# A change to a kernel

A Trainium2 kernel in raw Bass. Each change is traced through the code before it is run; then its result is given, and at the end why.

## The inputs

From the reference program:

~~~python
kernel_name = 'mk_adaln_d1_jaxref_r8_2d99ca'
_drawn_inputs = setup_inputs
def setup_inputs(seed: int=0):
    np.random.seed(seed)
    _w = jnp.asarray
    def _L0_attn_setup():
        import jax, jax.numpy as jnp
        import numpy as np
        B, S, D = (2, 256, 128)
        H = 16
        DK = 128
        DV = 128
        EPS = 1e-05
        key = jax.random.key(seed)
        k1, k2, k3, k4 = jax.random.split(key, 4)
        x = jax.random.normal(k1, (B, S, D), dtype=jnp.float32)
        Wq = jax.random.normal(k2, (DK, D), dtype=jnp.float32) * 0.02
        Wk = jax.random.normal(k3, (DK, D), dtype=jnp.float32) * 0.02
        Wv = jax.random.normal(k4, (DV, D), dtype=jnp.float32) * 0.02
        return {'x': x, 'Wq': Wq, 'Wk': Wk, 'Wv': Wv}
    _L0_attn_in = _L0_attn_setup()
    def _L0_ffn_setup():
        import jax, jax.numpy as jnp
        import numpy as np
        B, S, D, H, E, K = (2, 256, 128, 256, 8, 2)
        key = jax.random.key(seed)
        ks = jax.random.split(key, 8)
        s_in = 1.0 / np.sqrt(D)
        s_hid = 1.0 / np.sqrt(H)
        return {'x': jax.random.normal(ks[0], (B, S, D), dtype=jnp.float32), 'w1': jax.random.normal(ks[1], (E, D, H), dtype=jnp.float32) * s_in, 'b1': jax.random.normal(ks[2], (E, H), dtype=jnp.float32) * 0.01, 'w2': jax.random.normal(ks[3], (E, D, H), dtype=jnp.float32) * s_in, 'b2': jax.random.normal(ks[4], (E, H), dtype=jnp.float32) * 0.01, 'w3': jax.random.normal(ks[5], (E, H, D), dtype=jnp.float32) * s_hid, 'b3': jax.random.normal(ks[6], (E, D), dtype=jnp.float32) * 0.01, 'gate_w': jax.random.normal(ks[7], (D, E), dtype=jnp.float32) * s_in}
    _L0_ffn_in = _L0_ffn_setup()
    _L0_c = _w((lambda *s: np.random.randn(*s).astype(np.float32) * 0.05)(16, 128))
    _L0_wmod = _w((lambda *s: np.random.randn(*s).astype(np.float32) * 0.05)(128, 6 * 128) * 128 ** (-0.5))
    _d = {'L0_attn_x': _L0_attn_in['x'], 'L0_attn_Wq': _L0_attn_in['Wq'], 'L0_attn_Wk': _L0_attn_in['Wk'], 'L0_attn_Wv': _L0_attn_in['Wv'], 'L0_ffn_w1': _L0_ffn_in['w1'], 'L0_ffn_b1': _L0_ffn_in['b1'], 'L0_ffn_w2': _L0_ffn_in['w2'], 'L0_ffn_b2': _L0_ffn_in['b2'], 'L0_ffn_w3': _L0_ffn_in['w3'], 'L0_ffn_b3': _L0_ffn_in['b3'], 'L0_ffn_gate_w': _L0_ffn_in['gate_w'], 'L0_c': _L0_c, 'L0_wmod': _L0_wmod}
    _x0 = _d['L0_attn_x']
    _d['L0_attn_x'] = jax.random.normal(jax.random.fold_in(jax.random.key(seed), 1), (16, 512, 128), dtype=_x0.dtype)
    del _x0
    return _d
def setup_inputs(seed=0):
    import zlib
    import numpy as np
    out = dict(_drawn_inputs(seed))
    spreads = {}
    factors = {'L0_attn_Wq': 8.0,
     'L0_attn_Wk': 8.0,
     'L0_attn_Wv': 8.0,
     'L0_ffn_b1': 50.381,
     'L0_ffn_b2': 53.035,
     'L0_ffn_b3': 30.673}
    for name, (base, spread) in spreads.items():
        noise = np.random.default_rng([zlib.crc32(name.encode()), seed]).standard_normal(out[name].shape)
        drawn = base * np.exp(spread * noise) if base else spread * noise
        out[name] = jnp.asarray(drawn.astype(out[name].dtype))
    for name, factor in factors.items():
        out[name] = (out[name] * factor).astype(out[name].dtype)
    return out
~~~

## The kernel

This version passes the check below. Parts that the changes do not touch are left out, as marked.

~~~python
from contextlib import ExitStack
import numpy as np
import concourse.bass as bass
from concourse import mybir
F32 = mybir.dt.float32
BF16 = mybir.dt.bfloat16
F32R = mybir.dt.float32r
U32 = mybir.dt.uint32
I32 = mybir.dt.int32
ALU = mybir.AluOpType
ACT = mybir.ActivationFunctionType
AX_X = mybir.AxisListType.X
P = 128
NB, S, D = 16, 512, 128
HEADS, DK = 16, 8
G = D // DK
TOK = S // HEADS
PARTS = 3
SPREAD = 3
Q_SLOTS = ((0, 0, 0, 2), (1, 0, 1, 2), (2, 0, 0, 1), (2, 1, 0, 1))
K_SLOTS = ((0, 0, 0, 2), (1, 0, 0, 1), (1, 1, 0, 1), (2, 0, 1, 2))
ROWS = 6 * DK
HALF = 64
N8 = HEADS // 2
# ... lines 25 to 29 left out
PAIR = 2 * TOK
MCOLS = 32
BUFS = 3
TT = S // P
E, HID = 8, 256
HC = HID // P
EPS = 1e-5
BLK = 512
BT = BLK // P
MARKS = (6, 13, NB)
# ... lines 40 to 44 left out
SPARE = E * CAP
LEVELS = len(MARKS)
WIDE = D + 2
AT_W, AT_TOKEN = D, D + 1
IDLE_TOKEN = 2 * NB * S
IDLE = 16
IDLE_STEP = 2 * 2 * TT
# ... lines 52 to 60 left out
WCOPY = 4
# ... lines 62 to 64 left out
DMA = 16
FRONT = ("x_turn", "q", "k", "v")
def misc_uses(b):
# ... lines 68 to 75 left out
    if b == NB:
        uses = [u for u in uses if u[1] not in ("z_turn", "max_rows") or u[2] == b - 1]
        uses += [(2, "count", 0, 0), (3, "count", 1, 0)]
    return sorted(u for u in uses if 0 <= u[2] < NB)
def misc_table():
# ... lines 81 to 83 left out
    order += [
        ("z_turn", 14, 0), ("mean", 15, 0), ("var", 15, 0), ("h_turn", 14, 0), ("z_turn", 15, 0), ("logits", 14, 0),
        ("pos", 14, 0), ("h_turn", 15, 0), ("logits", 15, 0), ("pos", 15, 0), ("count", 2, 0),
# ... lines 87 to 95 left out
def head(group, h):
    return h % 2, 2 * group + h // 2
def build(nc, x, wqT, wkT, wvT, w1, b1T, w2, b2T, w3, b3, gate_w, cT, wmod, out):
    ctx = ExitStack()
    with ctx:
        def sb(name, shape, dt=F32):
            return ctx.enter_context(nc.sbuf_tensor(name, shape, dt))
        def sem(name):
            return ctx.enter_context(nc.semaphore(name))
        def dram(name, shape, dt=F32):
            return nc.dram_tensor(name, shape, dt, kind="Internal").ap()
        q_dram = dram("q_dram", [2, PARTS, DK, HEADS, G, TOK], BF16)
        k_dram = dram("k_dram", [2, PARTS, DK, HEADS, G, TOK], BF16)
# ... lines 109 to 121 left out
        before = sb("before", [P, P])
# ... lines 123 to 132 left out
        c_sb = sb("c_sb", [P, NB])
        c_silu = sb("c_silu", [P, NB])
        mod = sb("mod", [P, 6, NB])
        mod_abs = sb("mod_abs", [P, 2, NB])
        mod_sign = sb("mod_sign", [P, 2, NB])
# ... lines 138 to 144 stand in the diff
        x_shift = sb("x_shift", [P, NB * TT])
        neg_max = sb("neg_max", [P, 2, 2, MCOLS // 2])
        max_rest = sb("max_rest", [P, 2, MCOLS // 2])
        max_parts = sb("max_parts", [P, 2, PARTS, MCOLS // 2], BF16)
        max_rows = sb("max_rows", [PARTS * MCOLS, P], BF16)
# ... lines 150 to 176 left out
        rows = sb("rows", [P, 2, 2, TT, WIDE])
# ... lines 178 to 219 left out
        Qt, Kt = [], []
        with ExitStack() as attention:
            def pair(i):
                Qt.append(attention.enter_context(nc.sbuf_tensor(f"Qt{i}", [P, N8, S], BF16)))
                Kt.append(attention.enter_context(nc.sbuf_tensor(f"Kt{i}", [P, N8, S], BF16)))
            pair(0)
            Vt = attention.enter_context(nc.sbuf_tensor("Vt", [P, 2, HEADS * 4, 2 * DK], F32))
            v_land = attention.enter_context(nc.sbuf_tensor("v_land", [P, HEADS * 4, DK], F32))
# ... lines 228 to 236 left out
            q_parts = attention.enter_context(nc.sbuf_tensor("q_parts", [P, PARTS, S], BF16))
            k_parts = attention.enter_context(nc.sbuf_tensor("k_parts", [P, PARTS, S], BF16))
            for i in range(1, BUFS):
                pair(i)
        x_first = [t[:].rearrange("p n q -> p (n q)").bitcast(F32).rearrange("p (b t c) -> p b t c", t=TT, c=D)
                   for t in (Qt[1], Kt[1], Qt[2], Kt[2])]
# ... lines 243 to 274 left out
        s_clear = sem("s_clear")
        s_clear_odd = sem("s_clear_odd")
# ... lines 277 to 282 left out
        s_mod_stored = sem("s_mod_stored")
        s_bias_in = sem("s_bias_in")
        s_w3b = sem("s_w3b")
        s_misc_full = sem("s_misc_full")
        s_misc_read = sem("s_misc_read")
        s_x_in = sem("s_x_in")
# ... lines 289 to 294 stand in the diff
        s_x_norm = sem("s_x_norm")
        s_x_scaled = sem("s_x_scaled")
        s_h_stored = sem("s_h_stored")
        s_split_q = [sem(f"s_split_q{i}") for i in range(4)]
        s_split_k = [sem(f"s_split_k{i}") for i in range(4)]
        s_q_stored = sem("s_q_stored")
        s_k_stored = sem("s_k_stored")
        s_v_stored = sem("s_v_stored")
        s_q_landed = [sem(f"s_q_landed{i}") for i in range(2)]
        s_k_landed = [sem(f"s_k_landed{i}") for i in range(2)]
# ... lines 305 to 393 left out
        def has(b, first, last):
            return not isinstance(b, int) or first <= b <= last
# ... lines 396 to 411 left out
        def split(eng, src, rest, parts, done, k):
            eng.tensor_copy(parts[:, 0], src).then_inc(done[0], 1)
            eng.wait_ge(done[0], k + 1)
            eng.tensor_tensor(rest, src, parts[:, 0], ALU.subtract).then_inc(done[1], 1)
# ... lines 416 to 418 left out
            eng.tensor_tensor(parts[:, 2], rest, parts[:, 1], ALU.subtract).then_inc(done[3], 1)
        def set_ones(eng, buf, done):
            for first in (32, HALF + 32):
                eng.memset(Kt[buf][first:first + 32].rearrange("p n q -> p (n q)").bitcast(I32), TWO_ONES)\
                    .then_inc(done, 1)
        @block.sync
        def _(sp):
# ... lines 426 to 428 left out
            for dst, src in (
                (wq_sb[:], wqT), (wk_sb[:], wkT), (wv_sb[:], wvT), (gw_sb[:], gate_w),
            ):
                sp.dma_start(dst, src).then_inc(s_w, DMA)
# ... lines 433 to 436 left out
            def x_load(b):
                wait_apart(sp, s_x_norm, TT * b)
                sp.dma_start(x_in[:], x[b].rearrange("(t p) c -> p t c", p=P)).then_inc(s_x_in, DMA)
            def front_store(b, what):
                if what == "x_turn":
                    wait_apart(sp, s_misc_read, misc_index("x_turn", b) + 1)
                    sp.dma_start(h_dram[b], hT[:]).then_inc(s_h_stored, DMA)
                if what == "q":
                    sp.wait_ge(s_split_q[3], b + 1)
                    if b >= 2:
                        sp.wait_ge(s_q_landed[b % 2], b // 2 * LOADS * DMA)
                    for i in range(PARTS):
                        sp.dma_start(q_dram[b % 2, i].rearrange("d n g s -> g d n s"),
                                     q_parts[:, i].rearrange("c (n s) -> c n s", s=TOK)).then_inc(s_q_stored, DMA)
                if what == "k":
                    sp.wait_ge(s_split_k[3], b + 1)
                    if b >= 2:
                        sp.wait_ge(s_k_landed[b % 2], b // 2 * LOADS * DMA)
                    for i in range(PARTS):
                        sp.dma_start(k_dram[b % 2, i].rearrange("d n g s -> g d n s"),
                                     k_parts[:, i].rearrange("c (n s) -> c n s", s=TOK)).then_inc(s_k_stored, DMA)
                if what == "v":
                    sp.wait_ge(s_misc_read, misc_index("v", b) + 1)
                    sp.wait_ge(s_v_loaded, b * 4 * DMA)
                    sp.dma_start(v_dram.rearrange("(t p) c -> p t c", p=P), v_f[:]).then_inc(s_v_stored, DMA)
            def q_load(b):
                buf = b % BUFS
# ... lines 464 to 470 stand in the diff
                        row = HALF * a + group + SPREAD * DK * i
                        rows = slice(row, row + SPREAD * DK * count - group, SPREAD)
                        sp.dma_start(Qt[buf][rows].rearrange("r n q -> r (n q)"),
                                     q_dram[b % 2, part:part + count, :, N8 * a:N8 * a + N8]
                                     .rearrange("i d n g s -> (i d) (n g s)")).then_inc(s_q_landed[b % 2], DMA)
            def k_load(b):
# ... lines 477 to 484 stand in the diff
                for group, i, part, count in K_SLOTS:
                    for a in range(2):
                        row = HALF * a + group + SPREAD * DK * i
                        rows = slice(row, row + SPREAD * DK * count - group, SPREAD)
                        sp.dma_start(Kt[buf][rows].rearrange("r n q -> r (n q)"),
                                     k_dram[b % 2, part:part + count, :, N8 * a:N8 * a + N8]
                                     .rearrange("i d n g s -> (i d) (n g s)")).then_inc(s_k_landed[b % 2], DMA)
            def v_load(b):
# ... lines 493 to 495 left out
                for g in range(4):
                    sp.dma_start(
                        v_land[32 * g:32 * g + TOK].rearrange("p (n i) d -> p n (i d)", n=HEADS),
                        v_dram.rearrange("(n p) (g w) -> g p n w", p=TOK, g=4)[g]).then_inc(s_v_loaded, DMA)
            def back_load(b, par):
# ... lines 501 to 506 left out
                for a in range(2):
                    for i in range(2):
                        row = 32 * (a + 2 * i)
                        sp.dma_start(den[HALF * a:HALF * a + HALF, TOK * i:TOK * i + TOK],
                                     o_dram[par, row + DK].rearrange("j (g s) -> j g s", s=TOK))\
                            .then_inc(s_den, DMA)
                for a in range(2):
                    for i in range(2):
                        row = 32 * (a + 2 * i)
                        sp.dma_start(num[:, 2 * a + i],
                                     o_dram[par, row:row + DK].rearrange("d j (g s) -> g d j s", s=TOK))\
# ... lines 518 to 521 left out
            def inv_load(b, par):
                sp.wait_ge(s_inv_stored, (b + 1) * DMA)
                sp.dma_start(den_inv[:], inv_dram[par].rearrange("(g o) s -> g o s", o=1).broadcast_to([G, DK, S]))\
# ... lines 525 to 532 left out
            def mod_load(f):
                if f >= 2:
                    sp.wait_ge(s_h_row, 2 * (f - 1))
                elif f == 0:
# ... lines 537 to 539 left out
            def idle_fill(k):
                sp.wait_ge(s_idle_row, k + 2)
                first = SPARE + IDLE_STEP * P * k
                sp.dma_start(rows_dram[first:first + IDLE_STEP * P].rearrange("(p j) c -> p (j c)", p=P),
                             rows[:].rearrange("p f k t c -> p (f k t c)")).then_inc(s_idle_filled, DMA)
            def idle_store():
                sp.wait_ge(s_table, IDLE_KNOWN)
                for e in range(E):
                    at = sp.value_load(idle_at[0:1, e:e + 1], min_val=0, max_val=SPARE)
                    idle = SPARE + e * BLK
                    sp.dma_start(rows_dram[bass.ds(at, BLK)], rows_dram[idle:idle + BLK]).then_inc(s_idle, DMA)
            def group_ready(g):
                for par in range(2):
                    count = sum(1 for f in range(MARKS[1 + g]) if f % 2 == par)
                    sp.wait_ge(s_scattered[par], 2 * TT * count * DMA)
# ... lines 555 to 557 left out
            def row_load(n):
# ... lines 559 to 561 left out
                at = sp.value_load(block_at[g][0:1, i:i + 1], min_val=0, max_val=SPARE + (IDLE - 1) * BLK)
                if n >= RING:
                    scattered(sp, n - RING)
                sp.dma_start(row_in[n % RING][:].rearrange("p t c -> p (t c)"),
                             rows_dram[bass.ds(at, BLK)].rearrange("(p t) c -> p (t c)", t=BT))\
                    .then_inc(s_row_in[n % RING], DMA)
            def attention_over():
# ... lines 569 to 577 left out
                sp.wait_ge(s_split_q[3], NB)
                sp.wait_ge(s_split_k[3], NB)
                sp.wait_ge(s_q_stored, NB * PARTS * DMA)
                sp.wait_ge(s_k_stored, NB * PARTS * DMA)
# ... lines 582 to 599 left out
            def stage(b, par):
                if b == 0:
                    q_load(1)
                    k_load(1)
                    x_load(3)
                if has(b, 1, NB - 4):
                    x_load(b + 3)
# ... lines 607 to 614 left out
                if has(b, 1, NB - 2):
                    q_load(b + 1)
                    k_load(b + 1)
# ... lines 618 to 625 left out
                if has(b, 0, NB - 3):
                    front_store(b + 2, "x_turn")
                    front_store(b + 2, "q")
                    front_store(b + 2, "k")
                if has(b, 0, NB - 2):
                    v_load(b + 1)
                if has(b, 0, NB - 3):
                    front_store(b + 2, "v")
# ... lines 634 to 639 left out
            def expert_load():
                for k, src in enumerate((w1, w2)):
                    sp.dma_start(w12_parts[:, :, 1, HID * k:HID * (k + 1)].bitcast(F32), src.rearrange("e i h -> i e h"))\
                        .then_inc(s_expert_w, DMA)
                for c in range(HC):
                    sp.dma_start(w3b_all[:, :, c * D:(c + 1) * D], w3[:, c * P:(c + 1) * P].rearrange("e p d -> p e d"))\
                        .then_inc(s_expert_w, DMA)
                for k, src in enumerate((b1T, b2T)):
                    sp.dma_start(bias_sb[:, HC * k:HC * k + HC], src.rearrange("(c p) e -> p c e", p=P))\
# ... lines 649 to 660 stand in the diff
            v_load(0)
            front_store(1, "q")
            front_store(1, "k")
            front_store(1, "v")
            sp.wait_ge(s_mod_rows, 1)
# ... lines 666 to 706 left out
        def _(pool):
# ... lines 708 to 734 left out
            def split_q(b):
                wait_apart(pool, s_misc_read, misc_index("q", b) + 1)
                if later(b):
                    wait_apart(pool, s_q_stored, b * PARTS * DMA)
                split(pool, q_f[:], q_rest[:], q_parts, s_split_q, b)
            def split_k(b):
                wait_apart(pool, s_misc_read, misc_index("k", b) + 1)
                if later(b):
                    wait_apart(pool, s_k_stored, b * PARTS * DMA)
                split(pool, k_f[:], k_rest[:], k_parts, s_split_k, b)
# ... lines 745 to 750 left out
            def relay_v(b, par):
                wait_apart(pool, s_v_loaded, (b + 1) * 4 * DMA)
                if later(b, 2):
                    wait_apart(pool, s_pv, (b - 1) * QUADS)
                pool.tensor_copy(Vt[:, par, :, 0:DK], v_land[:]).then_inc(s_v_relaid, 1)
            def x_power(first, last):
# ... lines 757 to 762 stand in the diff
            def f_move(f):
                pool.tensor_scalar(f_mean_neg[:], f_mv[:, :, 0], -1.0, None, ALU.mult).then_inc(s_f_neg, 1)
                pool.wait_ge(s_f_neg, f + 1)
                pool.wait_ge(s_f_rstd, f + 1)
                if f:
                    pool.wait_ge(s_f_norm, TT * f)
                pool.tensor_tensor(f_shift[:], f_mean_neg[:], f_rstd[:], ALU.mult).then_inc(s_f_shift, 1)
            def y_move(b):
# ... lines 771 to 773 left out
                pool.tensor_tensor(y_scale[:], mod[:, 2, b:b + 1], y_rstd[:], ALU.mult).then_inc(s_y_scale, 1)
                pool.tensor_scalar(y_mean_neg[:], y_mean[:], -1.0, None, ALU.mult).then_inc(s_y_neg, 1)
                pool.wait_ge(s_y_scale, b + 1)
                pool.wait_ge(s_y_neg, b + 1)
                pool.tensor_tensor(y_shift[:], y_mean_neg[:], y_scale[:], ALU.mult).then_inc(s_y_shift, 1)
            def gap(f):
# ... lines 780 to 782 left out
                pool.tensor_tensor(top_gap[:], top[:, :, 0], top[:, :, 1], ALU.subtract).then_inc(s_gap, 1)
            def gap_one(f):
# ... lines 785 to 787 left out
                pool.tensor_scalar(gap_sum[:], gap_exp[:], 1.0, None, ALU.add).then_inc(s_score, 1)
            def second_score(f):
                pool.wait_ge(s_score, 3 * f + 2)
                pool.tensor_tensor(score[:, 1], gap_exp[:], score[:, 0], ALU.mult).then_inc(s_score, 1)
            def places(f):
                pool.wait_ge(s_misc_read, misc_index("pos", f) + 1)
                pool.tensor_tensor(placed[:], pick[:], pos[:].unsqueeze(1).broadcast_to([P, 2, TT, E]), ALU.mult)\
# ... lines 795 to 798 left out
                pool.tensor_tensor(sums[0][:], placed[:, :, :, 0:4], placed[:, :, :, 4:8], ALU.add).then_inc(s_sums, 1)
                pool.wait_ge(s_sums, 2 * f + 1)
                pool.tensor_tensor(sums[1][:], sums[0][:, :, :, 0:2], sums[0][:, :, :, 2:4], ALU.add).then_inc(s_sums, 1)
                pool.wait_ge(s_sums, 2 * f + 2)
                pool.tensor_tensor(slot_f[:].unsqueeze(3), sums[1][:, :, :, 0:1], sums[1][:, :, :, 1:2], ALU.add)\
                    .then_inc(s_slot_f, 1)
            def x_rows(b):
                at = slice(TT * b, TT * b + TT)
# ... lines 807 to 809 left out
                pool.tensor_tensor(x_norm[:], x_in[:], x_rstd[:, at].unsqueeze(2).broadcast_to([P, TT, D]), ALU.mult)\
                    .then_inc(s_x_scaled, 1)
                pool.wait_ge(s_x_scaled, b - 2)
                pool.tensor_tensor(x_norm[:], x_norm[:], x_shift[:, at].unsqueeze(2).broadcast_to([P, TT, D]), ALU.add)\
# ... lines 814 to 817 left out
            def y_normal(b):
# ... lines 819 to 821 left out
                pool.tensor_tensor(y_scale[:], mod[:, 2, b:b + 1], y_rstd[:], ALU.mult).then_inc(s_y_scale, 1)
# ... lines 823 to 825 left out
                pool.tensor_scalar(z[:], y[:], y_mean[:], y_scale[:], ALU.subtract, ALU.mult).then_inc(s_z, 1)
            def add_h(b):
                pool.wait_ge(s_back, (b + 1) * 6 * DMA)
                for a in range(2):
                    half = slice(S // 2 * a, S // 2 * (a + 1))
                    pool.tensor_tensor(attn[:, half].rearrange("p (j i s) -> p j i s", j=4, i=2),
                                       num[:, 2 * a:2 * a + 2].rearrange("p i (j s) -> p j i s", s=TOK),
                                       den_inv[:, half].rearrange("p (j i s) -> p j i s", j=4, i=2), ALU.mult)\
# ... lines 834 to 837 left out
                pool.tensor_tensor(y[:], attn[:], h_back[:], ALU.add).then_inc(s_y, 1)
# ... lines 839 to 841 left out
            def front_rows(f):
# ... lines 843 to 845 left out
                pool.tensor_tensor(f_scaled[:], f_norm[:], mod_all[:, par, 1].unsqueeze(1).broadcast_to([P, TT, D]),
                                   ALU.mult).then_inc(s_f_scaled, 1)
# ... lines 848 to 852 left out
                for k in range(2):
                    pool.tensor_tensor(rows[:, par, k, :, 0:D], f_scaled[:],
                                       mod_all[:, par, 0].unsqueeze(1).broadcast_to([P, TT, D]), ALU.add)\
                        .then_inc(s_h_row, 1)
                tokens(f)
            def tokens(f):
                if f >= NB - 2:
                    pool.wait_ge(s_scattered[f % 2], 2 * TT * (f // 2) * DMA)
                for k in range(2):
                    pool.iota(rows[:, f % 2, k, :, AT_TOKEN].bitcast(I32), [[2 * P, TT]], base=2 * S * f + k,
                              channel_multiplier=2).then_inc(s_token, 1)
            def idle_rows(k):
# ... lines 865 to 867 left out
                pool.iota(rows[:].rearrange("p f k t c -> p (f k t) c")[:, :, AT_TOKEN].bitcast(I32), [[1, IDLE_STEP]],
                          base=IDLE_TOKEN + IDLE_STEP * P * k, channel_multiplier=IDLE_STEP).then_inc(s_idle_row, 1)
            def front_hits(f):
# ... lines 871 to 874 left out
                pool.tensor_tensor(hits[:], pick[:, 0], pick[:, 1], ALU.add).then_inc(s_hits, 1)
# ... lines 876 to 880 left out
                for t in range(1, TT + 1):
                    pool.wait_ge(s_ahead, (TT + 1) * f + t)
                    to = ahead[:, par, t] if t < TT else in_all[:, mark_of(f)]
                    pool.tensor_tensor(to, ahead[:, par, t - 1], hits[:, t - 1], ALU.add).then_inc(s_ahead, 1)
                pool.wait_ge(s_ahead, (TT + 1) * (f + 1))
            def front_slots(f):
# ... lines 887 to 892 left out
                pool.tensor_copy(rows[:, par, :, :, AT_W], score[:]).then_inc(s_w_col, 1)
# ... lines 894 to 897 left out
            def scatter(f, k):
                for t in range(TT):
                    pool.indirect_dma_start(rows_dram, bass.IndirectOffsetOnAxis(ap=slot[:, k, t:t + 1], axis=0),
                                            rows[:, f % 2, k, t], None).then_inc(s_scattered[f % 2], DMA)
# ... lines 902 to 952 left out
            set_ones(pool, 0, s_clear)
            pool.wait_ge(s_clear, 3)
            x_power(1, 2)
            x_power(2, 3)
            split_q(1)
            split_k(1)
# ... lines 959 to 968 stand in the diff
                pool.wait_ge(s_y_row, n + 1)
                for t in range(BT):
                    pool.indirect_dma_start(y2_dram,
                                            bass.IndirectOffsetOnAxis(
                                                ap=row_in[n % RING][:, t, AT_TOKEN:AT_TOKEN + 1].bitcast(U32), axis=0),
# ... lines 974 to 986 left out
        def _(dve):
# ... lines 988 to 992 left out
            def modulation():
# ... lines 994 to 997 left out
                link(dve.tensor_scalar(scales, scales, 1.0, None, ALU.add))
                link(dve.tensor_scalar(mod_sign[:], gates, 0.0, 2.0, ALU.is_ge, ALU.mult))
                link(dve.tensor_scalar(mod_sign[:], mod_sign[:], 1.0, None, ALU.subtract))
                link(dve.tensor_tensor(mod_abs[:], mod_sign[:], gates, ALU.mult))
                link(dve.tensor_scalar(mod_abs[:], mod_abs[:], 0.25, None, ALU.max))
                dve.tensor_tensor(gates, mod_sign[:], mod_abs[:], ALU.mult).then_inc(s_mod, 1)
# ... lines 1004 to 1010 left out
            def root(out, src, n, done):
                guess, t = root_i[:, 0:n], root_t[:, 0:n]
                root_put(dve.tensor_copy(t, src.bitcast(I32)))
                root_put(dve.tensor_scalar(guess, t, -0.5, float(ROOT_GUESS), ALU.mult, ALU.add))
                for i in range(ROOT_STEPS):
                    at = out if i else guess.bitcast(F32)
                    root_put(dve.tensor_tensor(t, at, at, ALU.mult))
                    root_put(dve.scalar_tensor_tensor(t, src, -0.5, t, ALU.mult, ALU.mult))
                    last = dve.scalar_tensor_tensor(out, t, 1.5, at, ALU.add, ALU.mult)
# ... lines 1020 to 1022 left out
            def aggregate(st, mv, k, s_st, s_mv):
                wait_apart(dve, s_st, TT * (k + 1))
                for t in range(TT):
                    dve.bn_aggr(mv[:, t], st[:, t]).then_inc(s_mv, 1)
            def front_stats(b):
                if b == 0:
# ... lines 1029 to 1043 stand in the diff
                dve.tensor_scalar(x_ve[:, at], x_mv[:, at, 1], EPS, None, ALU.add).then_inc(s_x_ve, 1)
            def front_shift(first, last):
                at = slice(TT * first, TT * last)
                dve.wait_ge(s_x_rstd, x_group(first) + 1)
                dve.scalar_tensor_tensor(x_shift[:, at], x_mv[:, at, 0], -1.0, x_rstd[:, at], ALU.mult, ALU.mult)\
                    .then_inc(s_x_shift, 1)
# ... lines 1050 to 1065 left out
            def front_hits(f):
# ... lines 1067 to 1070 left out
                dve.tensor_tensor(hits[:], pick[:, 0], pick[:, 1], ALU.add).then_inc(s_hits, 1)
# ... lines 1072 to 1076 left out
                for t in range(1, TT + 1):
                    dve.wait_ge(s_ahead, (TT + 1) * f + t)
                    to = ahead[:, par, t] if t < TT else in_all[:, mark_of(f)]
                    dve.tensor_tensor(to, ahead[:, par, t - 1], hits[:, t - 1], ALU.add).then_inc(s_ahead, 1)
                dve.wait_ge(s_ahead, (TT + 1) * (f + 1))
            def end_stats(b):
                dve.wait_ge(s_y, b + 1)
                dve.bn_stats(y_stats[:], y[:]).then_inc(s_y_stats, 1)
                wait_apart(dve, s_y_stats, b + 1)
                dve.bn_aggr(y_mv[:], y_stats[:]).then_inc(s_y_mv, 1)
            def end_mean(b):
# ... lines 1088 to 1092 left out
                dve.tensor_tensor(y_dev[:], y_mv[:, 0:1], y_mean[:], ALU.subtract).then_inc(s_y_dev, 1)
            def end_square(b):
                dve.wait_ge(s_y_dev, b + 1)
                dve.scalar_tensor_tensor(y_sq[:], y_dev[:], y_dev[:], y_mv[:, 1:2], ALU.mult, ALU.add).then_inc(s_y_sq, 1)
            def end_var(b):
                dve.wait_ge(s_misc_full, misc_index("var", b) + 1)
                dve.tensor_scalar(y_ve[:], misc[:, 0:1], EPS, None, ALU.add).then_inc(s_misc_read, 1)
# ... lines 1100 to 1102 left out
            def end_shift(b):
# ... lines 1104 to 1106 left out
                dve.tensor_tensor(y_scale[:], mod[:, 2, bass.ds(b, 1)], y_rstd[:], ALU.mult).then_inc(s_y_scale, 1)
                dve.wait_ge(s_y_scale, b + 1)
                dve.scalar_tensor_tensor(y_shift[:], y_mean[:], -1.0, y_scale[:], ALU.mult, ALU.mult)\
                    .then_inc(s_y_shift, 1)
            def end_x2(b):
# ... lines 1112 to 1116 left out
                dve.tensor_tensor(x2_out[:].rearrange("p t c -> p (t c)"), misc[:],
                                  x_back[:].rearrange("p t c -> p (t c)"), ALU.add).then_inc(s_misc_read, 1)
            def front_x2(f, tiles):
                dve.wait_ge(s_misc_read, misc_index("z_turn", f) + 1)
                for t in tiles:
                    dve.bn_stats(f_stats[:, t], x2_out[:, t]).then_inc(s_f_stats, 1)
            def front_sums(f):
# ... lines 1124 to 1126 left out
                if f >= NB - 2:
                    dve.wait_ge(s_f_mv, TT * (f + 1))
                    dve.tensor_scalar(f_ve[:], f_mv[:, :, 1], EPS, None, ALU.add).then_inc(s_f_ve, 1)
                    dve.wait_ge(s_f_ve, f + 1)
                    root(f_rstd[:], f_ve[:], TT, s_f_rstd)
            def front_rows(f):
# ... lines 1133 to 1135 left out
                dve.tensor_tensor(f_scaled[:], f_norm[:], mod_all[:, par, 1].unsqueeze(1).broadcast_to([P, TT, D]),
                                  ALU.mult).then_inc(s_f_scaled, 1)
                dve.wait_ge(s_f_scaled, f + 1)
                dve.wait_ge(s_scattered[par], 2 * TT * (f // 2) * DMA)
                dve.tensor_tensor(rows[:, par, 0, :, 0:D], f_scaled[:],
                                  mod_all[:, par, 0].unsqueeze(1).broadcast_to([P, TT, D]), ALU.add).then_inc(s_h_row, 1)
            def front_shift2(f):
                dve.wait_ge(s_f_rstd, f + 1)
                dve.scalar_tensor_tensor(f_shift[:], f_mv[:, :, 0], -1.0, f_rstd[:], ALU.mult, ALU.mult).then_inc(s_f_shift, 1)
# ... lines 1145 to 1152 left out
            def front_tied(f):
                dve.wait_ge(s_top, TT * (f + 1))
                if f >= NB - 2:
                    dve.wait_ge(s_gap_exp, f)
                    dve.tensor_tensor(top_gap[:], top[:, :, 0], top[:, :, 1], ALU.subtract).then_inc(s_gap, 1)
# ... lines 1158 to 1160 left out
            def front_best(f, k):
                if k == 0:
                    dve.wait_ge(s_tied, f + 1)
                    dve.tensor_tensor(coded[:], tied[:], code8[:].unsqueeze(1).unsqueeze(1).broadcast_to([P, 2, TT, E]),
                                      ALU.mult).then_inc(s_coded, 1)
                dve.wait_ge(s_coded, 2 * f + 1 + k)
                dve.tensor_reduce(best[:, k], coded[:, k], AX_X, ALU.max).then_inc(s_best, 1)
            def front_pick(f, k):
# ... lines 1169 to 1175 left out
                if k == 0:
                    dve.wait_ge(s_pick, 2 * f + 1)
                    dve.scalar_tensor_tensor(coded[:, 1], pick[:, 0], -2.0 * E, coded[:, 1], ALU.mult, ALU.add)\
# ... lines 1179 to 1195 left out
            def front_score(f):
                dve.wait_ge(s_gap_exp, f + 1)
                dve.tensor_scalar(gap_sum[:], gap_exp[:], 1.0, None, ALU.add).then_inc(s_score, 1)
# ... lines 1199 to 1203 left out
                dve.tensor_tensor(score[:, 1], gap_exp[:], score[:, 0], ALU.mult).then_inc(s_score, 1)
            def front_place(f):
                dve.wait_ge(s_misc_full, misc_index("pos", f) + 1)
                dve.tensor_tensor(placed[:], pick[:], misc[:, 0:TT * E].rearrange("p (t e) -> p t e", e=E)
                                  .unsqueeze(1).broadcast_to([P, 2, TT, E]), ALU.mult).then_inc(s_misc_read, 1)
# ... lines 1209 to 1211 left out
                dve.tensor_reduce(slot_f[:], placed[:], AX_X, ALU.add).then_inc(s_slot_f, 1)
            def count(m):
                dve.wait_ge(s_misc_full, misc_index("count", m) + 1)
# ... lines 1215 to 1217 left out
                dve.tensor_tensor(counts[:, m], misc[0:1, 0:E], region[0:1], ALU.subtract).then_inc(s_misc_read, 1)
# ... lines 1219 to 1223 left out
            def table_levels():
                dve.wait_ge(s_misc_read, misc_index("count", 1) + 1)
                dve.wait_ge(s_first_e, 1)
                put(dve.tensor_scalar(n_i[:, 0:2], counts[:, 0:2], float(BLK - 1), None, ALU.add))
# ... lines 1228 to 1233 left out
            def table_taken():
                put(dve.tensor_scalar(capped[:], upto[:, 0:2].rearrange("p v e -> p (v e)"), float(FULL), None, ALU.min))
                put(dve.tensor_tensor(level[:, 0], capped[:, E:2 * E], capped[:, E - 1:2 * E - 1], ALU.subtract))
                put(dve.tensor_tensor(level[:, 0], level[:, 0], level[:, 1], ALU.add))
                put(dve.tensor_tensor(level[:, 1], level[:, 0], rounded[:, 0], ALU.max))
            def table_rest():
                dve.wait_ge(s_misc_read, misc_index("count", 2) + 1)
                put(dve.tensor_copy(level[:, 2], rounded[:, 1]))
                put(dve.tensor_scalar(n_i[:, 0], counts[:, 2], float(BLK - 1), None, ALU.add))
                put(dve.tensor_scalar(n_i[:, 0], n_i[:, 0], 9, None, ALU.logical_shift_right))
                put(dve.tensor_copy(level[:, 3], n_i[:, 0]))
            def table_upto(v):
                j = E * v
                seen = upto_all[:, 0:j * E].rearrange("p (v a e) -> p v a e", a=E, e=E)
                put(dve.tensor_tensor(quota[:, 0:v], level[:, 1:v + 1], level[:, 0:v], ALU.subtract))
                put(dve.tensor_tensor(seen, first_e[:].unsqueeze(1).broadcast_to([1, v, E, E]),
                                      quota[:, 0:v].unsqueeze(2).broadcast_to([1, v, E, E]), ALU.mult))
                put(dve.tensor_reduce(upto[:, 0:v], seen, AX_X, ALU.add))
                for i in range(1, v):
                    put(dve.tensor_tensor(upto[:, i], upto[:, i], upto[:, i - 1, E - 1:E].broadcast_to([1, E]), ALU.add))
                put(dve.scalar_tensor_tensor(starts[:, 0:j].rearrange("p (v e) -> p v e", e=E), level[:, 0:v], float(BLK),
                                             region[0:1].unsqueeze(1).broadcast_to([1, v, E]), ALU.mult, ALU.add))
                put(dve.memset(starts[:, j:j + 1], float(SPARE + IDLE // 2 * BLK)))
                put(dve.tensor_tensor(jump[:, 0:j], starts[:, 1:j + 1], starts[:, 0:j], ALU.subtract))
                put(dve.scalar_tensor_tensor(jump[:, 0:j], quota[:, 0:v].rearrange("p v e -> p (v e)"), -float(BLK),
                                             jump[:, 0:j], ALU.mult, ALU.add))
            def table_blocks(g, v):
# ... lines 1261 to 1264 left out
                put(dve.tensor_reduce(block_e_f[:, 0:nb], past, AX_X, ALU.add))
                for i in range(1, v):
                    put(dve.scalar_tensor_tensor(block_e_f[:, 0:nb], past[:, :, E * i - 1], -float(E), block_e_f[:, 0:nb],
                                                 ALU.mult, ALU.add))
                put(dve.tensor_scalar(block_e_f[:, 0:nb], block_e_f[:, 0:nb], float(E - 1), None, ALU.min))
                put(dve.tensor_copy(block_e[g][:], block_e_f[:, 0:nb]))
                put(dve.tensor_tensor(past, past, jump[:, 0:j].unsqueeze(1).broadcast_to([1, nb, j]), ALU.mult))
                put(dve.tensor_reduce(block_at_f[:, 0:nb], past, AX_X, ALU.add))
                put(dve.scalar_tensor_tensor(block_at_f[:, 0:nb], block_no[:, 0:nb], float(BLK), block_at_f[:, 0:nb],
                                             ALU.mult, ALU.add))
                put(dve.tensor_tensor(block_at_f[:, 0:nb], block_at_f[:, 0:nb], starts[:, 0:1].broadcast_to([1, nb]), ALU.add))
                put(dve.tensor_copy(block_at[g][:], block_at_f[:, 0:nb]))
                assert table_step[0] == TABLE[g], table_step[0]
            def side(b, r, h):
# ... lines 1279 to 1311 left out
                if b == NB and (r, h) == (3, 0):
                    count(0)
                if b == NB and (r, h) == (4, 0):
                    count(1)
# ... lines 1316 to 1322 left out
                if b == NB and (r, h) == (11, 0):
                    for n in range(2):
                        weights(n)
                    for n in range(2):
                        first(n)
# ... lines 1328 to 1339 left out
            def first(n):
                dve.wait_ge(s_ht, n + 1)
                dve.tensor_copy(ht_first[n % 2][:], ht_bank[:]).then_inc(s_ht_first, 1)
            def rest(n):
# ... lines 1344 to 1346 left out
                dve.tensor_tensor(ht_rest[n % 2][:], ht_bank[:], ht_first[n % 2][:].bitcast(F32), ALU.subtract)\
# ... lines 1348 to 1356 left out
            def expert_rest(k):
                dve.wait_ge(s_w_first, WCOPY)
                at = slice(HID * k, HID * (k + 1))
                dve.tensor_tensor(w12_parts[:, :, 1, at], w12_parts[:, :, 1, at].bitcast(F32),
                                  w12_parts[:, :, 0, at].bitcast(F32), ALU.subtract).then_inc(s_w_rest, 1)
            dve.memset(pv_bank[:], 0.0).then_inc(s_clear, 1)
            front_stats(0)
            front_sum(0)
            front_variance(0, 1)
# ... lines 1366 to 1368 left out
            split(dve, q_f[:], q_rest[:], q_parts, s_split_q, 0)
            dve.wait_ge(s_misc_read, misc_index("k", 0) + 1)
            split(dve, k_f[:], k_rest[:], k_parts, s_split_k, 0)
            for b in (1, 2):
                front_stats(b)
                front_sum(b)
                front_variance(b, b + 1)
            front_stats(3)
            front_shift(1, 2)
# ... lines 1378 to 1386 stand in the diff
                    0: lambda: (end_inv(NB - 1), end_x2(NB - 2), front_x2(NB - 2, range(TT)), front_sums(NB - 2),
                                front_shift2(NB - 2)),
                    2: lambda: (end_stats(NB - 1), front_rows(NB - 2)), 3: lambda: (end_mean(NB - 1), end_square(NB - 1)),
                    4: lambda: (end_var(NB - 1), end_shift(NB - 1)),
                    6: lambda: (end_x2(NB - 1), front_x2(NB - 1, range(TT)), front_sums(NB - 1), front_shift2(NB - 1)),
                    7: lambda: (front_choice(NB - 2), front_hits(NB - 2)), 8: lambda: (front_rows(NB - 1), front_place(NB - 2)),
                    9: lambda: front_score(NB - 2), 10: lambda: (front_choice(NB - 1), front_hits(NB - 1)),
                    11: lambda: front_place(NB - 1), 12: lambda: (front_score(NB - 1), count(2), table_rest(), table_upto(3)),
# ... lines 1395 to 1400 left out
            def gate(n, c):
# ... lines 1402 to 1405 left out
                dve.scalar_tensor_tensor(hidden[n % 2][:, c], up_value[c][:], w3b_cur[n % 3][:, AT_B2 + c:AT_B2 + c + 1],
                                         gate_act[c], ALU.add, ALU.mult).then_inc(s_hid, 1)
            def weigh(n):
# ... lines 1409 to 1411 left out
                dve.tensor_tensor(y_rows[n % Y_RING][:], y_bank[:].rearrange("p (t c) -> p t c", t=BT),
                                  row_in[n % RING][:, :, AT_W:AT_W + 1].broadcast_to([P, BT, D]), ALU.mult)\
                    .then_inc(s_y_row, 1)
            def finish(b):
# ... lines 1416 to 1422 left out
                dve.tensor_tensor(y_sum, y2[:, :, 0], y2[:, :, 1], ALU.add).then_inc(s_y_sum, 1)
# ... lines 1424 to 1426 left out
                dve.tensor_tensor(y_gated, y_sum, gb_all[:, b].unsqueeze(1).broadcast_to([P, TT, D]), ALU.mult)\
                    .then_inc(s_y_gated, 1)
                dve.wait_ge(s_y_gated, b + 1)
                dve.tensor_tensor(x2_all[:, b], y_gated, x2_all[:, b], ALU.add).then_inc(s_fin, 1)
# ... lines 1431 to 1446 left out
        def _(act):
            act.wait_ge(s_c, DMA)
            act.activation(c_silu[:], c_sb[:], ACT.Silu).then_inc(s_c_silu, 1)
            def evacuate(what, b, g=0):
# ... lines 1451 to 1456 left out
                if what == "q":
                    if later(b):
                        act.wait_ge(s_split_q[1], b)
                    ins = act.activation(q_f[:], misc[:], ACT.Copy)
                if what == "k":
                    if later(b):
                        act.wait_ge(s_split_k[1], b)
# ... lines 1464 to 1468 left out
                if what == "max_rows":
                    if g or later(b):
                        act.wait_ge(s_max_moved, (2 * b + g) * MOVES * DMA)
                    ins = act.activation(max_rows[:], misc_bf[0:PARTS * MCOLS, 0:P], ACT.Copy)
# ... lines 1473 to 1491 left out
            def max_move(b, side):
                act.wait_ge(s_misc_read, misc_index("max_rows", b, side) + 1)
                for a in range(2):
                    row, at = HALF * a + ROWS, PARTS * MCOLS // 2 * a
                    act.dma_start(Qt[b % BUFS][row:row + PARTS, 4 * side:4 * side + 4]
                                  .rearrange("i n (c p) -> i (n c) p", p=P),
                                  max_rows[at:at + PARTS * MCOLS // 2]).then_inc(s_max_moved, DMA)
# ... lines 1499 to 1520 left out
            def expert_first(i):
                act.wait_ge(s_expert_w, (2 + HC) * DMA)
                at = slice(E // WCOPY * i, E // WCOPY * (i + 1))
                act.activation(w12_parts[:, at, 0], w12_parts[:, at, 1].bitcast(F32), ACT.Copy).then_inc(s_w_first, 1)
# ... lines 1525 to 1531 left out
            def stage(b, par):
# ... lines 1533 to 1553 left out
                for r in range(QUADS):
                    before(r)
                    if r < LAG and has(b, 1, NB):
                        exps(b - 1, r + QUADS - LAG, lambda: halfway(r))
                    elif r >= LAG and has(b, 0, NB - 1):
                        exps(b, r - LAG, lambda: halfway(r))
                    else:
# ... lines 1561 to 1570 stand in the diff
            front_norm(2, range(TT))
            over_stages(act, stage)
            def piece(n):
                steps = {
                    1: lambda: front_norm2(NB - 2, range(TT)), 2: lambda: row_copy(NB - 2),
                    5: lambda: (end_z(NB - 1), evacuate("h_turn", NB - 2)), 7: lambda: front_norm2(NB - 1, range(TT)),
# ... lines 1577 to 1581 left out
            def row_copy(f):
                act.wait_ge(s_h_row, 2 * f + 1)
                act.activation(rows[:, f % 2, 1, :, 0:D], rows[:, f % 2, 0, :, 0:D], ACT.Copy).then_inc(s_h_row, 1)
            def first(n):
# ... lines 1586 to 1624 left out
            for n in range(N_BLOCKS):
# ... lines 1626 to 1630 left out
                if n + 2 < N_BLOCKS:
                    first(n + 2)
# ... lines 1633 to 1641 left out
        def _(pe):
# ... lines 1643 to 1647 left out
            def fill(what, b, g=0):
# ... lines 1649 to 1662 left out
                if what == "max_rows":
                    pe.wait_ge(s_split_max[3], 2 * b + g + 1)
                    ins = pe.transpose(misc_bf[0:PARTS * MCOLS, 0:P], max_parts[:].rearrange("p a i n -> p (a i n)"),
# ... lines 1666 to 1676 left out
                if what == "h_turn":
                    pe.wait_ge(s_h_row, 2 * b + 1)
                    for t in range(TT):
                        ins = pe.transpose(misc[:, P * t:P * t + P], rows[:, b % 2, 0, t, 0:D], ident[:])
# ... lines 1681 to 1689 left out
                if what == "count":
# ... lines 1691 to 1693 left out
            def pass_a(b, r, h):
                g, c = r // 4, r % 4
                a, n = head(g, h)
                first = HALF * a
                m = b * STEPS + 4 * r + h
                if r + h == 0:
                    pe.wait_ge(s_q_landed[b % 2], (b // 2 + 1) * LOADS * DMA)
                    pe.wait_ge(s_k_landed[b % 2], (b // 2 + 1) * LOADS * DMA)
                if m >= 3:
                    pe.wait_ge(s_max, m - 2)
                pe.matmul(score_a[m % 3][:], Qt[b % BUFS][first:first + ROWS, n, P * c:P * c + P],
                          Kt[b % BUFS][first:first + ROWS, n], start=True, stop=True).then_inc(s_a, 1)
            def pass_b(b, j, k):
                g, c = j // 4, j % 4
                a, n = head(g, k ^ 1)
                first = HALF * a
# ... lines 1710 to 1714 left out
                pe.matmul(score_b[m % 3][:], Kt[b % BUFS][first:first + ROWS + PARTS, n, P * c:P * c + P],
                          Qt[b % BUFS][first:first + ROWS + PARTS, n], start=True, stop=True).then_inc(s_b, 1)
            def values(b, par, j):
# ... lines 1718 to 1723 left out
                for h in range(4):
                    a, n = head(g, h)
                    ins = pe.matmul(pv_bank[32 * h:32 * h + 2 * DK, :], Vt[:, par, 4 * (N8 * a + n) + c],
# ... lines 1727 to 1736 left out
            def up(n, c):
# ... lines 1738 to 1744 left out
                for k, to in enumerate((up_gate[c], up_value[c])):
                    at = slice(HID * k + P * c, HID * k + P * c + P)
# ... lines 1747 to 1849 left out
~~~

## The check

Each version is built for the chip and then run in the instruction-level simulator with its race detector on. The run must end, and the outputs must be finite and agree with the reference within bounds. A version can fail by a data race, a semaphore race, a deadlock, NaN or inf, wrong values, a read of memory that it has not written, or a refusal by the build. The simulator fills memory that was never written with NaN and refuses most reads of bytes that still belong to an earlier tile.

## Change 1, to the kernel above

~~~diff
--- before.py
+++ after.py
@@ -138,7 +138,9 @@
         mod_rows = sb("mod_rows", [NB, 3, D])
         bias_sb = sb("bias_sb", [P, 2 * HC + 1, E])
         probs = sb("probs", [P, 8, S])
-        x_stats = sb("x_stats", [P, 2, TT, 6])
+        x_stats = sb("x_stats", [P, NB, TT, 6])
+        x_apart = sb("x_apart", [P, (NB - 3) * TT])
+        x_inner = sb("x_inner", [P, (NB - 3) * TT])
         x_mv = sb("x_mv", [P, NB * TT, 2])
         x_ve = sb("x_ve", [P, NB * TT])
         x_rstd = sb("x_rstd", [P, NB * TT])
@@ -289,6 +291,7 @@
         s_x_first = [sem(f"s_x_first{i}") for i in range(4)]
         s_x_stats = sem("s_x_stats")
         s_x_mv = sem("s_x_mv")
+        s_x_halves = sem("s_x_halves")
         s_x_ve = sem("s_x_ve")
         s_x_rstd = sem("s_x_rstd")
         s_x_shift = sem("s_x_shift")
@@ -464,7 +467,7 @@
                 if b >= BUFS:
                     sp.wait_ge(s_b, (b - BUFS + 1) * STEPS)
                 elif b:
-                    sp.wait_ge(s_x_mv, NB * TT)
+                    sp.wait_ge(s_x_stats, NB * TT)
                 sp.wait_ge(s_q_stored, (b + 1) * PARTS * DMA)
                 for group, i, part, count in Q_SLOTS:
                     for a in range(2):
@@ -477,8 +480,6 @@
                 buf = b % BUFS
                 if b >= BUFS:
                     sp.wait_ge(s_b, (b - BUFS + 1) * STEPS)
-                elif b == 0:
-                    sp.wait_ge(s_clear, 3)
                 else:
                     sp.wait_ge(s_clear_odd, 2 * b)
                 sp.wait_ge(s_k_stored, (b + 1) * PARTS * DMA)
@@ -649,12 +650,17 @@
                         .then_inc(s_bias_in, DMA)
                 sp.dma_start(bias_sb[:, 2 * HC], b3.rearrange("e d -> d e"), allow_slow_non_contiguous=True)\
                     .then_inc(s_bias_in, DMA)
+            x_load(1)
+            for i in range(PARTS):
+                sp.wait_ge(s_split_q[(0, 2, 3)[i]], 1)
+                sp.dma_start(q_dram[0, i].rearrange("d n g s -> g d n s"),
+                             q_parts[:, i].rearrange("c (n s) -> c n s", s=TOK)).then_inc(s_q_stored, DMA)
+            for i in range(PARTS):
+                sp.wait_ge(s_split_k[(0, 2, 3)[i]], 1)
+                sp.dma_start(k_dram[0, i].rearrange("d n g s -> g d n s"),
+                             k_parts[:, i].rearrange("c (n s) -> c n s", s=TOK)).then_inc(s_k_stored, DMA)
             front_store(0, "x_turn")
-            x_load(1)
-            front_store(0, "q")
-            front_store(0, "k")
             q_load(0)
-            k_load(0)
             front_store(0, "v")
             x_load(2)
             front_store(1, "x_turn")
@@ -757,6 +763,21 @@
                 at = slice(TT * first, TT * last)
                 pool.wait_ge(s_x_ve, x_group(first) + 1)
                 pool.tensor_tensor(x_rstd[:, at], x_ve[:, at], neg_half[:, at], ALU.pow).then_inc(s_x_rstd, 1)
+            def x_halves(first):
+                at = slice(TT * first, NB * TT)
+                even, odd = (x_stats[:, first:NB, :, 3 * k:3 * k + 3].rearrange("p b t c -> p (b t) c") for k in range(2))
+                pool.wait_ge(s_x_stats, NB * TT)
+                pool.tensor_tensor(x_mv[:, at, 0], even[:, :, 1], odd[:, :, 1], ALU.add).then_inc(s_x_halves, 1)
+                pool.tensor_tensor(x_apart[:], even[:, :, 1], odd[:, :, 1], ALU.subtract).then_inc(s_x_halves, 1)
+                pool.tensor_tensor(x_inner[:], even[:, :, 2], odd[:, :, 2], ALU.add).then_inc(s_x_halves, 1)
+                pool.wait_ge(s_x_halves, 3)
+                pool.tensor_scalar(x_mv[:, at, 0], x_mv[:, at, 0], 0.5, None, ALU.mult).then_inc(s_x_mv, (NB - first) * TT)
+                pool.tensor_tensor(x_apart[:], x_apart[:], x_apart[:], ALU.mult).then_inc(s_x_halves, 1)
+                pool.tensor_scalar(x_inner[:], x_inner[:], 1.0 / D, EPS, ALU.mult, ALU.add).then_inc(s_x_halves, 1)
+                pool.wait_ge(s_x_halves, 5)
+                pool.tensor_scalar(x_apart[:], x_apart[:], 0.25, None, ALU.mult).then_inc(s_x_halves, 1)
+                pool.wait_ge(s_x_halves, 6)
+                pool.tensor_tensor(x_ve[:, at], x_inner[:], x_apart[:], ALU.add).then_inc(s_x_ve, 1)
             def f_sums(f):
                 pool.wait_ge(s_f_mv, TT * (f + 1))
                 pool.tensor_scalar(f_ve[:], f_mv[:, :, 1], EPS, None, ALU.add).then_inc(s_f_ve, 1)
@@ -959,10 +980,10 @@
             pool.memset(rows[:], 0.0).then_inc(s_idle_row, 1)
             idle_rows(0)
             pool.wait_ge(s_idle_row, 2)
-            pool.wait_ge(s_x_mv, NB * TT)
+            pool.wait_ge(s_x_stats, NB * TT)
             set_ones(pool, 1, s_clear_odd)
             set_ones(pool, 2, s_clear_odd)
-            pool.wait_ge(s_clear_odd, 4)
+            x_halves(3)
             x_power(3, NB)
             over_stages(pool, stage)
             def scatter_y(n):
@@ -1029,15 +1050,13 @@
                     dve.wait_ge(s_x_in, DMA)
                 else:
                     dve.wait_ge(s_x_first[b // 4], DMA)
-                if b >= 2:
-                    dve.wait_ge(s_x_mv, TT * (b - 1))
                 src = x_in if b == 0 else x_first[b // 4][:, b % 4]
                 for t in range(TT):
-                    dve.bn_stats(x_stats[:, b % 2, t], src[:, t]).then_inc(s_x_stats, 1)
+                    dve.bn_stats(x_stats[:, b, t], src[:, t]).then_inc(s_x_stats, 1)
             def front_sum(b):
                 dve.wait_ge(s_x_stats, TT * (b + 1))
                 for t in range(TT):
-                    dve.bn_aggr(x_mv[:, TT * b + t], x_stats[:, b % 2, t]).then_inc(s_x_mv, 1)
+                    dve.bn_aggr(x_mv[:, TT * b + t], x_stats[:, b, t]).then_inc(s_x_mv, 1)
             def front_variance(first, last):
                 at = slice(TT * first, TT * last)
                 dve.wait_ge(s_x_mv, TT * last)
@@ -1378,9 +1397,6 @@
             front_shift(2, 3)
             for b in range(4, NB):
                 front_stats(b)
-                front_sum(b - 1)
-            front_sum(NB - 1)
-            front_variance(3, NB)
             over_stages(dve, stage)
             def piece(n):
                 steps = {
@@ -1561,10 +1577,21 @@
                         halfway(r)
                     if r <= LAG and (r + QUADS - LAG) % 4 == 0 and has(b, 1, NB):
                         copy_o(b - 1, (r + QUADS - LAG) // 4 - 1)
+            def k_load():
+                act.wait_ge(s_clear, 3)
+                act.wait_ge(s_k_stored, PARTS * DMA)
+                for group, i, part, count in K_SLOTS:
+                    for a in range(2):
+                        row = HALF * a + group + SPREAD * DK * i
+                        rows = slice(row, row + SPREAD * DK * count - group, SPREAD)
+                        act.dma_start(Kt[0][rows].rearrange("r n q -> r (n q)"),
+                                      k_dram[0, part:part + count, :, N8 * a:N8 * a + N8]
+                                      .rearrange("i d n g s -> (i d) (n g s)")).then_inc(s_k_landed[0], DMA)
             front_norm(0, range(TT))
             act.wait_ge(s_mod, 1)
             for what in FRONT:
                 evacuate(what, 0)
+            k_load()
             front_norm(1, range(TT))
             for what in FRONT:
                 evacuate(what, 1)
~~~

### Trace

1. The diff, hunk by hunk.
- SBUF: `x_stats` grows from `[P, 2, TT, 6]` to `[P, NB, TT, 6]`; new `x_apart`, `x_inner`, each `[P, 52]`.
- New semaphore `s_x_halves`.
- SP `q_load`, b = 1, 2: waits `s_x_stats >= 64` in place of `s_x_mv >= 64`; guards `Qt[1]`, `Qt[2]`.
- SP `k_load`: the `b == 0` branch with `s_clear >= 3` goes.
- SP prologue: `x_load(1)` comes first; batch-0 q and k stores written out per part, waiting `s_split_q/k[(0, 2, 3)[i]]`; `front_store(0, "x_turn")` moves behind them; `k_load(0)` leaves SP.
- Pool `x_halves(3)`: reads `x_stats`, writes `x_mv[:, 12:64, 0]`, `x_apart`, `x_inner`, `x_ve[:, 12:64]`; increments `s_x_mv`, `s_x_ve`, `s_x_halves`.
- Pool prologue: waits `s_x_stats >= 64` before `set_ones(1)`, `set_ones(2)`; drops `pool.wait_ge(s_clear_odd, 4)`.
- DVE `front_stats`/`front_sum`: index `b` for `b % 2`; the `s_x_mv` wait goes.
- DVE prologue: `front_sum(3..15)` and `front_variance(3, NB)` go.
- ACT: a new `k_load()` fills `Kt[0]` from `k_dram[0]`, incrementing `s_k_landed[0]`.

2. Space. `x_stats` goes from 2·4·6·4 = 192 to 1536 bytes; `x_apart` and `x_inner` add 208 each. Growth is 1760 bytes per partition. Most allocations are left out, so the total cannot be formed.

3. The `x_first` alias. `x_first` views `Qt[1], Kt[1], Qt[2], Kt[2]`; its readers in the printed code are the `bn_stats` of `front_stats(1..15)`. `s_x_stats` gains 4 per batch: 4 after b = 0, 32 after b = 7, 64 after b = 15. Can `q_load(1)` or `set_ones(1)` overwrite bytes still being read? Both wait for 64, which needs all 64 increments, each attached to its `bn_stats`. Whether `front_norm(1)`, `front_norm(2)` read `x_first` is left out; `x_load(1)` and `x_load(2)` point to `x_in`. SP's `k_load(1)` waits `s_clear_odd >= 2`, and that follows Pool's wait for 64.

4. The removed `if b >= 2: dve.wait_ge(s_x_mv, ...)`. It protected reuse of slot `b % 2`. Each batch now writes `x_stats[:, b, t]` once, so nothing is overwritten. `front_sum(b)` keeps `wait_ge(s_x_stats, TT * (b + 1))`: 4, 8, 12 for b = 0, 1, 2.

5. `s_x_mv` counts. DVE gives 4, 8, 12 from `front_sum(0..2)`; Pool adds (16 − 3)·4 = 52, total 64. Could Pool's 52 meet `front_variance(2, 3)`'s wait for 12? Pool's increment follows `s_x_stats >= 64`, whose last increments come from DVE instructions issued after DVE passed that wait. The wait is behind it. Also `x_power(2, 3)` earlier on Pool waits `s_x_ve >= 3`, which follows all twelve `bn_aggr`.

6. `x_halves(3)` inside. `at = slice(12, 64)`, 52 columns; `x_stats[:, 3:16, :, 0:3]` merges `(b t)` since the b step of 24 equals 4·6; 13·4 = 52 matches `x_apart`. All operands are fp32 SBUF, which GpSimd reaches. The Trainium skill ("GPSIMD Engine Reference") warns that consecutive Pool instructions are no barrier, so each dependency is checked:
- three writes, count 3, wait 3, then the in-place halving of `x_mv`, the square, the scale of `x_inner`;
- square and scale bring 5, wait 5, then `× 0.25`;
- count 6, wait 6, then the add into `x_ve`.
Every read follows a wait on its writer. The halving of `x_mv` increments only `s_x_mv`.

7. The values. With six numbers per `bn_stats` read as count, mean, sum of squared deviations for even and for odd elements, 64 each: mean = (m_e + m_o)/2, variance = (M2_e + M2_o)/128 + (m_e − m_o)²/4. The code computes this plus `EPS`. The Trainium skill does not say what the six fields are; the formula is exact only if field 2 is count times variance.

8. `s_x_ve` and the reader of `x_mv[:, 12:64, 0]`. DVE gives 1, 2, 3, Pool the fourth, as `front_variance(3, NB)` did; `x_power(3, NB)` waits for it, which also orders the `x_ve` read after the add. `front_shift` waits only `s_x_rstd >= x_group(first) + 1` and reads `x_mv[:, at, 0]`. Before, the chain was: `bn_aggr` writes, `front_variance` waits `s_x_mv >= 64`, increments `s_x_ve`, Pool waits, increments `s_x_rstd`. That wait for 64 leaves with `front_variance(3, NB)`. Now the halving is followed on Pool by waits on `s_x_halves` and `s_x_ve` only, none of which it increments. In time, each Q7 core works its own partitions in order, so `x_power` finishing implies the halving ran before it on every core. As a semaphore chain it goes, in the printed lines, through the increments of later Pool instructions, not through the halving's own. The call of `front_shift(3, NB)` and any wait in front of it are left out; the increment by 52 keeps the total at 64 for such a wait. This stays a possible race, not a shown one.

9. The dropped `pool.wait_ge(s_clear_odd, 4)`. The four memsets write `Kt[1]`, `Kt[2]` rows 32–63 and 96–127; `x_halves` touches none of them. SP waits for 2 in `k_load(1)` and 4 in `k_load(2)`. Can 2 be met by a memset of `Kt[2]`? All increments come from Pool, whose queue is FIFO per core, and the four memsets were already issued without a wait between them; the removed line stood after all four, so it never separated them. PE reads those rows after `s_k_landed`, downstream of SP's wait.

10. Batch-0 stores. `done[0]` marks part 0, `done[3]` part 2; the line that increments `done[2]` is left out, and part 1 is the only write left for it. Three DMAs bring `s_q_stored` to 48; `q_load(0)` and `split_q(1)` wait for the full 48. The k side is alike.

11. Deadlock on SP. Order: `x_load(1)` needs `s_x_norm >= 4` from ACT's `front_norm(0)`; the stores need DVE's splits, which need ACT's `evacuate("q", 0)`, `evacuate("k", 0)`. Do these need `s_h_stored`, now later? For q and k the waits are under `later(b)`; at b = 0 nothing earlier exists to wait for. The next writer of `hT` is batch 1's `x_turn`, behind ACT's `k_load()`.

12. ACT `k_load()`. It waits `s_clear >= 3` (DVE's memset, two from `set_ones(pool, 0)`), the wait carried over from SP, and `s_k_stored >= 48`. SP reaches the k stores without needing anything after `evacuate("k", 0)`. Can later stores fill the 48? `front_store(1, "k")` needs `evacuate("k", 1)`, behind this wait on ACT. It issues 4·2 = 8 plain bf16 DMAs, legal from ACT. `s_k_landed[0]` reaches 128; PE and `front_store(2, "k")` wait for the full count, and `k_load(2)` adds only after `s_k_stored >= 144`, which follows that wait.

13. Weighing. No fault is certain from the printed lines: counts of `s_x_stats`, `s_x_mv`, `s_x_ve`, `s_k_landed[0]` all balance and no wait cycle appears. First among possible faults is the DVE read of the halved `x_mv[:, 12:64, 0]` in `front_shift`, then the field meaning in step 7, then space. The riskiest access is that read; `dve.wait_ge(s_x_rstd, x_group(first) + 1)` on a later instruction of the same Pool queue closes it in time. The forecast is a pass, with a data race as the likeliest alternative.

Verdict before the run: it passes the check (chance of passing: 58 in 100).

### Result

The version failed with a data race.

~~~text
RaceCondition: Serialization hazard (Pool instruction with Q7 core 0 writing SBUF partitions 32-47 then Pool instruction with Q7 core 2 writing SBUF partitions 32-47): the earlier instruction is Pool instruction #39 and engine Pool is only synchronized with Pool instructions through #36 when the current instruction issues; two Q7 cores both reading, or both writing, the same 16 SBUF partitions at the same time can corrupt data and hang the Pool engine (seen on trn2 hardware). Make the Pool engine wait for the earlier instruction's completion before it issues the current one.
Earlier instruction:
I-1996 :  PL Memset out=[dt.int32@Kt2_set+65536:[[2048, 32], [1, 2048]]] mode=Const constant=1065369472  update:S[s_clear_odd]++1
Current instruction:
I-1999 :  PL TensorTensor wait:S[s_x_stats]>=64 out=[dt.float32@x_mv_set+24:[[128, 128], [2, 52]]] in=[dt.float32@x_stats_set+73:[[384, 128], [6, 52]], dt.float32@x_stats_set+76:[[384, 128], [6, 52]]] op=AluOpType.add  update:S[s_x_halves]++1
~~~

## Trying a fix

The earlier instruction, Pool #39, is the `Kt2` memset of `set_ones(pool, 2, s_clear_odd)`; the current one is the first add of `x_halves(3)`. The memset's operand starts at partition 32, so its Q7 core 0 writes partitions 32-47. The add starts at partition 0, so its core 2 writes the same 16. Pool had synchronized through #36. The two `Kt1` memsets follow, then #39 and the second `Kt2` memset, with no wait for their completion: `s_x_stats` counts DVE work only. Deleting `pool.wait_ge(s_clear_odd, 4)` exposed this; step 9 compared bytes, not cores. A repair must make Pool wait for all four memsets before any 128-partition instruction. Count 4 directly before `x_halves(3)` covers both buffers and both row ranges. No other printed hunk removes a wait between Pool instructions with different start partitions.

~~~diff
--- before.py
+++ after.py
@@ -984,4 +984,5 @@
             set_ones(pool, 1, s_clear_odd)
             set_ones(pool, 2, s_clear_odd)
+            pool.wait_ge(s_clear_odd, 4)
             x_halves(3)
             x_power(3, NB)
~~~

Two `set_ones` calls give exactly four increments, all issued before the wait, so it can end and adds no cycle or space. The remaining risk is a fault hidden behind this one: the halved `x_mv` read by DVE through `s_x_rstd`, or the field meaning in `x_halves`. The original `k_load(1)` already relied on Pool's increments coming in queue order, with count 2 of four unseparated memsets, which favours a pass. Chance of passing: 85 in 100.

The patched version passed the check.

The run confirms that the restored wait clears the reported hazard; the patched version was not run on a chip. The patch cures the fault and takes back one deleted line. The other hunks passed only together, so none is proven alone.

## Why change 1 failed

The rule comes from the message: two Pool instructions in which different Q7 cores both write, or both read, the same 16 partitions need a completion wait between them, even on different tensors. The cores are counted from the start partition of the operand.

In the kernel before the change, `pool.wait_ge(s_clear_odd, 4)` separated the memsets from `x_power(3, NB)`. The message reports possible corruption and a hang, seen on trn2 hardware.

The trace in hindsight. Step 9 reached the dropped wait and closed it too soon, on two statements that are true but not enough: "`x_halves` touches none of them" and "the removed line stood after all four, so it never separated them". It compared bytes and asked about the memsets' own order, SP's waits and PE's reads, and did not ask what the wait held back: the next Pool instruction.

The printed code hinted at the wait's purpose: `set_ones(pool, 0, s_clear)` is followed by `pool.wait_ge(s_clear, 3)` before `x_power(1, 2)`, and `pool.wait_ge(s_idle_row, 2)` precedes the later memsets.

Step 6 cited the Pool warning but checked only inside `x_halves`. Step 8's "each Q7 core works its own partitions in order" does not hold for an instruction starting at partition 32; step 8 used it for 128-partition writes, where the message does not contradict it. The counts (1760 bytes, 64, 48, 128) hold.

Step 8's suspected read of `x_mv` stands unchanged in the patched version, and the check did not object. The call of `front_shift(3, NB)` and any wait before it are left out. Step 13 ranked that read first and did not list the Pool pair that failed, so its forecast of a pass was wrong.

To carry over. When a change removes a Pool wait on Pool's own semaphore, do not compare only the tensors of the Pool instructions on either side: count from each operand's start partition which Q7 core reads or writes which 16 partitions. Overlapping ranges with the same start partition put the same core on the same partitions and do not meet this hazard. Here a memset starting at partition 32 followed by a 128-partition write needed that completion wait.
